# A change to a kernel

A Trainium2 kernel in raw Bass for eight cores. Each change is traced through the code before it is run; then its result is given, and at the end why.

## The inputs

From the reference program:

~~~python
kernel_name = 'mk_hybrid_d1_jaxref_r8_d144c7'
~~~

The reference program's inputs, by name, type and shape, before any split over the cores:

~~~text
L0_attn_a_x: float32 [4, 1024, 128]
L0_attn_a_ln1_w: float32 [128]
L0_attn_a_ln1_b: float32 [128]
L0_attn_a_ln2_w: float32 [128]
L0_attn_a_ln2_b: float32 [128]
L0_attn_a_time_decay: float32 [128]
L0_attn_a_time_first: float32 [128]
L0_attn_a_tmk: float32 [128]
L0_attn_a_tmv: float32 [128]
L0_attn_a_tmr: float32 [128]
L0_attn_a_att_kw: float32 [128, 128]
L0_attn_a_att_vw: float32 [128, 128]
L0_attn_a_att_rw: float32 [128, 128]
L0_attn_a_att_ow: float32 [128, 128]
L0_attn_a_f_tmk: float32 [128]
L0_attn_a_f_tmr: float32 [128]
L0_attn_a_f_kw: float32 [512, 128]
L0_attn_a_f_rw: float32 [128, 128]
L0_attn_a_f_vw: float32 [128, 512]
L0_attn_b_Wq: float32 [128, 128]
L0_attn_b_bq: float32 [128]
L0_attn_b_Wk: float32 [128, 128]
L0_attn_b_bk: float32 [128]
L0_attn_b_Wv: float32 [128, 128]
L0_attn_b_bv: float32 [128]
L0_attn_b_Wo: float32 [128, 128]
L0_attn_b_bo: float32 [128]
L0_attn_b_gamma: float32 [128]
L0_attn_b_beta: float32 [128]
L0_attn_b_rel_bias: float32 [16, 32, 32]
L0_ffn_gate: float32 [128, 8]
L0_ffn_W1: float32 [8, 128, 256]
L0_ffn_b1: float32 [8, 256]
L0_ffn_W2: float32 [8, 256, 128]
L0_ffn_b2: float32 [8, 128]
~~~

## The kernel

This version passes the check below. Parts that the changes do not touch are left out, as marked.

~~~python
from contextlib import ExitStack
import numpy as np
import concourse.bass as bass
from concourse import mybir
F32 = mybir.dt.float32
BF16 = mybir.dt.bfloat16
F32R = mybir.dt.float32r
ALU = mybir.AluOpType
ACT = mybir.ActivationFunctionType
AX = mybir.AxisListType
P = 128
CORES = 8
B, T, C = 4, 1024, 128
PER_BATCH = CORES // B
NOWN = T // PER_BATCH
SLOTS = NOWN // P
TC = 256
NT = T // TC
CH = 512
NB = T // P
FB = 4
E, HB = 8, 2
# ... lines 23 to 29 stand in the diff
REL0 = QK_ROWS
# ... lines 31 to 36 stand in the diff
GRID_SCALE = ((S - 1) / (T - 1)) ** 2
Q_PARTS = (0, 0, 0, 1, 1, 2)
K_PARTS = (0, 1, 2, 0, 1, 0)
HALVES = 2
HQ, HS = NOWN // HALVES, SLOTS // HALVES
GROUPS = [(half, g) for half in range(HALVES) for g in range(HG)]
def banks_for_maxima(half):
    first = [[(j, slot, 0, CH, 0, False)] for j in range(HG) for slot in range(HS)] if half else []
    own = [[(j, 1, half * CH, CH, 0, True)] for j in range(HG)]
    short = [[(j + i, 0, half * CH, CH // 2, i * (CH // 2), True) for i in range(2)] for j in range(0, HG, 2)]
    return first + own + short
def packs_of_scores(half):
    pairs = [[[[(j, kb + i, 0, HQ, i * HQ) for i in range(2)] for j in (j0, j0 + 1)] for j0 in range(0, HG, 2)]
             for kb in range(0, 4 * half + 2, 2)]
    last = [[[(j, 4 * half + 2 + i, P, P, (j % 2) * HQ + i * P) for j in (j0, j0 + 1) for i in range(2)]
             for j0 in range(0, HG, 2)]]
    return pairs + [last]
ITEMS = [banks_for_maxima(half) for half in range(HALVES)]
PACKS = [packs_of_scores(half) for half in range(HALVES)]
UNITS = [(u, k, i) for u, (half, _) in enumerate(GROUPS) for k, pack in enumerate(PACKS[half]) for i in range(len(pack))]
NPR = 6
PACKED = {
# ... lines 59 to 63 left out
    "rel": [("rel", NH * S), ("grid_own", NOWN)],
    "bits": [("ident16", P), ("mask_t", 2 * P), ("pick_e", E)],
# ... lines 66 to 69 left out
def build(nc, x, w, out):
    with ExitStack() as ctx:
        def sb(name, shape, dt=F32):
            return ctx.enter_context(nc.sbuf_tensor(name, shape, dt))
# ... lines 74 to 78 left out
        with ExitStack() as room:
# ... lines 80 to 82 left out
            h_hi, h_lo = (product(name, [P, T]) for name in ("h_hi", "h_lo"))
# ... lines 84 to 86 left out
        under_gated = sb("under_gated", [P, GATED_WORDS])
        under_h = sb("under_h", [P, 2 * T])
        sb("under_weights", [P, 4 * E * HB * P])
        X = sb("X", [P, T])
        XP = sb("XP", [P, T])
        H = sb("H", [P, T + 1])
        cst, at_col = {}, {}
        for group, fields in PACKED.items():
# ... lines 95 to 97 left out
            cst[group] = sb(f"c_{group}", [P, sum(n for _, n in fields)], dt)
            at = 0
            for name, n in fields:
                at_col[name] = cst[group][:, at:at + n]
                at += n
        GT = sb("GT", [P, T], BF16)
        G3 = sb("G3", [P, NB, P], BF16)
        gate_small = sb("gate_small", [P, 5, CH // P * E])
        gate_m = sb("gate_m", [P, 3, CH // P])
        b2p = sb("b2p", [P, P], BF16)
        b2t = sb("b2t", [P, P])
        SQ = [sb(f"SQ{i}", [P, TC]) for i in range(2)]
        LNL = [sb(f"LNL{i}", [P, 2, TC]) for i in range(2)]
        RS = [sb(f"RS{i}", [P, 2, TC]) for i in range(2)]
        LTMP = [sb(f"LTMP{i}", [P, TC]) for i in range(2)]
        WIDE_BUFS = [(RS[1][:].rearrange("p a n -> p (a n)"), *(t[:].rearrange("p a n -> p (a n)").unsqueeze(1)
                                                                for t in (LNL[0], RS[0])),
                      LNL[1][:].rearrange("p a n -> p (a n)"))]
        LN_BUFS = [(SQ[i][:, :], LNL[i], RS[i], LTMP[i][:, :]) for i in range(2)]
        small = sb("small", [P, 8])
# ... lines 118 to 124 stand in the diff
        def words(ap):
            return ap.bitcast(F32) if ap.dtype != F32 else ap
        space = [[under_gated[:, :], GATED_WORDS, 0],
# ... lines 128 to 134 stand in the diff
            assert used + n <= size, (where, used, n, size)
            space[where][2] += n
            return ap[:, used:used + n]
        GATED, WORK, IN_KK, IN_QU, IN_QL, IN_VS = range(6)
        w1_raw = cut(IN_QL, E * HB * P).rearrange("p (e n) -> p e n", e=E)
        w2_raw = cut(IN_QL, E * HB * P).rearrange("p (e k n) -> p e k n", e=E, k=HB)
        REL3 = [cut(IN_KK, 3 * NOWN // 2).bitcast(BF16).rearrange("p (a n) -> p a n", a=3) for _ in range(HG)]
        c_rel = cut(IN_QU, NH * S + NOWN)
        rel, grid = c_rel[:, 0:NH * S], c_rel[:, NH * S:]
        RF = [cut(IN_QU, NOWN), cut(IN_QU, NOWN), rel, grid]
# ... lines 145 to 150 stand in the diff
        def tile(t, c, first=0):
            return t[:, first + c * TC:first + (c + 1) * TC]
        def chunk(t, q):
            return t[:, q * CH:(q + 1) * CH]
        s_x = [sem(f"x{i}_loaded") for i in range(NT)]
        s_c = {g: sem(f"c_{g}_loaded") for g in PACKED}
        s_w = sem("expert_weights_loaded")
        padded = sem("h_padded")
        def load_packed(e, g):
            rows = S if g == "rel" else P
            dst = c_rel[0:S] if g == "rel" else cst[g][:, :]
            e.dma_start(dst, w[g][0:rows]).then_inc(s_c[g], 16)
        class Norm:
            def __init__(self, tag, n, src, dst, src_ready, banks, twice=False, affine=None, keep=None,
                         bank_free=None, after=None, bufs=None, width=TC, var_banks=None):
                self.width, self.var_banks = width, var_banks
                self.bufs = bufs or LN_BUFS
                self.nb = len(self.bufs)
                self.n, self.src, self.dst, self.src_ready, self.banks = n, src, dst, src_ready, banks
# ... lines 170 to 185 left out
            def pe_centre(self, e, c):
# ... lines 187 to 192 left out
                e.matmul(self.cent_ps(c), at_col["centre"], self.src(c), start=True, stop=True,
# ... lines 194 to 199 left out
            def pe_var(self, e, c):
                e.wait_ge(self.squared, self.base + c + 1)
                e.matmul(self.var_ps(c), at_col["mean"], self.bufs[c % self.nb][0], start=True, stop=True,
# ... lines 203 to 218 left out
            def dve(self, e, c):
                e.wait_ge(self.scaled, self.base + c + 1)
                dst = self.dst(c)
                _, _, factors, plain = self.bufs[c % self.nb]
                if self.affine:
                    dst = plain
                    if c >= self.nb:
                        e.wait_ge(self.affined, self.base + c - self.nb + 1)
                ins = e.tensor_tensor(dst, self.cent_ps(c), factors[:, 0, :], ALU.mult)
                if self.keep:
                    ins = e.tensor_tensor(self.keep(c), self.cent_ps(c), factors[:, 1, :], ALU.mult)
                ins.then_inc(self.normed, 1)
            def act_affine(self, e, c):
                e.wait_ge(self.normed, self.base + c + 1)
                e.activation(self.dst(c), self.bufs[c % self.nb][3], ACT.Identity, scale=vec(self.affine[0]),
# ... lines 234 to 250 left out
        class TimeMix:
            PPC, AAC, BBC = (cut(GATED, T + 1) for _ in range(3))
            EA = [cut(WORK, 4 * TC).rearrange("p (a n) -> p a n", a=4) for _ in range(2)]
            PM = [cut(WORK, TC) for _ in range(2)]
            EV = [cut(WORK, TC) for _ in range(2)]
            NV = [cut(WORK, TC) for _ in range(2)]
            SG = [cut(GATED, 2 * TC).rearrange("p (a n) -> p a n", a=2) for _ in range(2)]
            G1 = [cut(GATED, TC) for _ in range(2)]
            G3 = [cut(GATED, TC) for _ in range(2)]
            RC = [cut(GATED, TC) for _ in range(2)]
            WM = cut(IN_KK, 6 * P).rearrange("p (m h n) -> p m h n", m=3, h=2)
# ... lines 262 to 277 left out
            def dve_prepare(self, e):
# ... lines 279 to 282 left out
                e.tensor_scalar(mix1, at_col["vecs"][:, TMK:FTMR + 1], -1.0, 1.0, ALU.mult, ALU.add)\
# ... lines 284 to 286 left out
                kvr = at_col["att_kvr"].rearrange("p (m n) -> p m n", m=3)
                for m in range(3):
                    e.tensor_scalar(self.WM[:, m, 0, :], kvr[:, m, :], vec(TMK + m), None, ALU.mult)
                    last = e.tensor_scalar(self.WM[:, m, 1, :], kvr[:, m, :], mix1[:, m:m + 1], None, ALU.mult)
# ... lines 291 to 320 left out
            def dve_exponents(self, e, c):
# ... lines 322 to 327 left out
                e.tensor_tensor_scan(self.hi(self.PPC, c), negw.to_broadcast([P, TC]), self.k(c),
# ... lines 329 to 348 left out
            def dve_scans(self, e, c):
                ex = self.EA[c % 2]
                e.wait_ge(self.exped, c + 1)
                e.tensor_tensor(self.EV[c % 2], ex[:, 1, :], self.v(c), ALU.mult).then_inc(self.ev, 1)
                if c:
                    e.wait_ge(self.bb, c)
                e.tensor_tensor_scan(self.hi(self.BBC, c), ex[:, 0, :], ex[:, 1, :], self.BBC[:, c * TC:c * TC + 1],
                                     ALU.mult, ALU.add).then_inc(self.bb, 1)
# ... lines 357 to 359 left out
                e.tensor_tensor_scan(self.hi(self.AAC, c), ex[:, 0, :], self.EV[c % 2], self.AAC[:, c * TC:c * TC + 1],
                                     ALU.mult, ALU.add).then_inc(self.aa, 1)
                e.tensor_tensor(self.NV[c % 2], ex[:, 3, :], self.v(c), ALU.mult).then_inc(self.nv, 1)
            def pool_sums(self, e, c):
# ... lines 364 to 367 left out
                e.tensor_tensor(self.G3[c % 2], ex[:, 2, :], self.lo(self.BBC, c), ALU.mult).then_inc(self.den0, 1)
# ... lines 369 to 371 left out
                e.tensor_tensor(self.G1[c % 2], ex[:, 2, :], self.lo(self.AAC, c), ALU.mult).then_inc(self.g, 1)
            def dve_den(self, e, c):
                e.wait_ge(self.sig, c + 1)
                e.wait_ge(self.den, c + 1)
                e.scalar_tensor_tensor(out=self.G3[c % 2], in0=self.SG[c % 2][:, 0, :], scalar=1.0, in1=self.G3[c % 2],
                                       op0=ALU.add, op1=ALU.mult).then_inc(self.num, 1)
# ... lines 378 to 381 left out
                e.tensor_tensor(self.NV[c % 2], self.NV[c % 2], self.SG[c % 2][:, 1, :], ALU.mult).then_inc(self.numa, 1)
# ... lines 383 to 389 left out
            def dve_rw(self, e, c):
                e.wait_ge(self.inv, c + 1)
                e.wait_ge(self.numa, c + 1)
                e.tensor_tensor(self.G1[c % 2], self.NV[c % 2], self.RC[c % 2], ALU.mult).then_inc(self.rw, 1)
            def pe_out(self, e, c):
# ... lines 395 to 398 left out
                e.matmul(self.o_ps, at_col["att_ow"], self.G1[c % 2], start=True, stop=True,
# ... lines 400 to 403 left out
        class ChannelMix:
            TK = [cut(IN_KK, TC) for _ in range(2)]
            XK = [cut(IN_KK, TC) for _ in range(2)]
            RL = [cut(IN_KK, FB * TC).rearrange("p (m n) -> p m n", m=FB) for _ in range(2)]
            SG = [cut(i, 2 * TC).rearrange("p (a n) -> p a n", a=2) for i in (WORK, IN_KK)]
            LG = [cut(IN_KK, TC) for _ in range(2)]
            WR = cut(IN_KK, 2 * P).rearrange("p (h n) -> p h n", h=2)
# ... lines 411 to 417 left out
            def dve_prepare(self, e, _):
                e.wait_ge(s_c["cm"], 16)
                e.tensor_scalar(self.WR[:, 0, :], at_col["f_rw"], vec(FTMR), None, ALU.mult)
                e.tensor_scalar(self.WR[:, 1, :], at_col["f_rw"], mix1[:, 4:5], None, ALU.mult).then_inc(self.weights, 1)
            def dve_mix(self, e, c):
# ... lines 423 to 425 left out
                e.tensor_scalar(self.TK[c % 2], tile(H2, c), mix1[:, 3:4], None, ALU.mult).then_inc(self.tk, 1)
                e.wait_ge(self.tk, c + 1)
                e.scalar_tensor_tensor(out=self.XK[c % 2], in0=tile(H2, c, 1), scalar=vec(FTMK), in1=self.TK[c % 2],
                                       op0=ALU.mult, op1=ALU.add).then_inc(self.xk, 1)
            def pe_r(self, e, c):
                ln2.wait_done(e, c + 1)
                if c == 0:
                    e.wait_ge(self.weights, 1)
                    e.wait_ge(rel_read, HG)
# ... lines 435 to 440 left out
            def pe_hidden(self, e, c):
# ... lines 442 to 444 left out
                wk = at_col["f_kw"]
# ... lines 446 to 468 left out
            def dve_square(self, e, c):
                r = self.RL[c % 2][:, 0:2, :]
                e.wait_ge(self.relu, c + 1)
                e.tensor_tensor(r, r, r, ALU.mult).then_inc(self.sq_dve, 1)
            def pool_square(self, e, c):
                r = self.RL[c % 2][:, 2:4, :]
                e.wait_ge(self.relu, c + 1)
                e.tensor_tensor(r, r, r, ALU.mult).then_inc(self.sq_pool, 1)
# ... lines 477 to 479 left out
            def pe_out(self, e, c):
# ... lines 481 to 486 left out
                wv = at_col["f_vw"]
# ... lines 488 to 491 left out
            def pool_sigmoid(self, e, c):
                t = self.SG[c % 2][:, 1, :]
                e.wait_ge(self.inv, c + 1)
                e.tensor_tensor(t, t, self.LG[c % 2], ALU.mult).then_inc(self.gate, 1)
            def dve_finish(self, e, c):
# ... lines 497 to 499 left out
                e.tensor_tensor(kv, self.o_ps, sigmoid, ALU.mult).then_inc(self.kv, 1)
# ... lines 501 to 507 left out
        class Experts:
            def __init__(self, tag, h, n, ln, x_acc, y_banks, z_free, y_free, after=None, pool_steps=()):
# ... lines 510 to 521 left out
                self.q0 = after.q0 + after.nch if after else 0
# ... lines 523 to 537 left out
            def pe_logits(self, e, c):
# ... lines 539 to 542 left out
                if c == 2:
                    e.wait_ge(self.turned_s, self.q0 + 1)
                for b in (2 * c, 2 * c + 1):
                    m = e.matmul(self.lg_ps[b * P // CH][:, b * E:(b + 1) * E], self.h[:, b * P:(b + 1) * P], at_col["gate"],
# ... lines 547 to 550 left out
            def chain0(self, q):
                return (self.q0 + q) * N_GATE
            def dve_gates(self, e, i):
                q, part = divmod(i, 4)
                nb, n = CH // P, [self.chain0(q) + (0, 2, 5, 9)[part]]
# ... lines 556 to 560 left out
                earlier = at_col["earlier"].rearrange("p (e j) -> p e j", e=E).unsqueeze(1).to_broadcast([P, nb, E, E])
                each, others = PA.unsqueeze(3).to_broadcast([P, nb, E, E]), PA.unsqueeze(2).to_broadcast([P, nb, E, E])
                G = G3[:, q * nb:(q + 1) * nb, :]
                def over(t):
                    return t.unsqueeze(2).to_broadcast([P, nb, E])
# ... lines 566 to 571 left out
                if part == 0:
# ... lines 573 to 575 left out
                elif part == 1:
                    e.wait_ge(self.expd, self.q0 + q + 1)
                    e.tensor_tensor(GR, others, each, ALU.is_gt)
                    step(e.tensor_tensor, GE, others, each, ALU.is_ge)
                    step(e.tensor_tensor, GE, GE, earlier, ALU.mult)
                    step(e.tensor_tensor, GE, GE, GR, ALU.max)
                elif part == 2:
                    step(e.tensor_reduce, RK, GE, AX.X, ALU.add)
                    step(e.scalar_tensor_tensor, out=PA, in0=RK, scalar=2.0, in1=PA, op0=ALU.is_lt, op1=ALU.mult)
                    step(e.tensor_reduce, m3, PA, AX.X, ALU.add)
                    step(e.reciprocal, m4, m3)
                else:
                    e.wait_ge(self.zeroed, self.r0 + 1)
                    after_last()
                    e.tensor_tensor(PN, PA, over(m4), ALU.mult)
                    step(e.tensor_tensor, G[:, :, 0:E], PA, over(m4), ALU.mult)
# ... lines 592 to 597 left out
                assert n[0] == self.chain0(q) + (2, 5, 9, N_GATE)[part]
# ... lines 599 to 602 left out
            def pe_turn(self, e, q):
                e.wait_ge(self.parts, self.q0 + q + 1)
# ... lines 605 to 607 left out
                for i in range(4):
                    m = e.transpose(self.turn_ps[:, i * P:(i + 1) * P], G3[:, 4 * q + i, :], at_col["ident16"])
                m.then_inc(self.turned, 1)
            def dve_turned(self, e, q):
                e.wait_ge(self.turned, self.q0 + q + 1)
# ... lines 613 to 631 left out
            def pe_spread(self, e, s):
                q, ex = divmod(s, E)
                e.wait_ge(self.turned_s, self.q0 + q + 1)
                if s:
                    e.wait_ge(self.gated, self.s0 + s)
                e.matmul(self.g_ps, at_col["pick_e"][:, ex:ex + 1].to_broadcast([P, P]),
                         GT[:, q * CH:(q + 1) * CH], start=True, stop=True).then_inc(self.spread, 1)
            def act_relu(self, e, s):
# ... lines 640 to 645 left out
                for k in range(HB):
                    ins = e.activation(R[s % 2][:, k, :], self.z_ps[s % 2][:, k, :], ACT.Relu,
                                       bias=at_col["b1"][:, ex * HB + k:ex * HB + k + 1])
                ins.then_inc(self.relu, 1)
            def dve_gate(self, e, s):
# ... lines 651 to 655 left out
                for _, ks in self.cuts(s):
                    e.tensor_tensor(HGT[s % 2][:, ks, :], R[s % 2][:, ks, :],
                                    self.g_ps.unsqueeze(1).to_broadcast([P, ks.stop - ks.start, CH]),
                                    ALU.mult).then_inc(self.gated, 1)
# ... lines 660 to 771 left out
        def dve_b2(e, _):
# ... lines 773 to 778 left out
            full = at_col["b2rep"]
            step(e.tensor_copy(b2p[:, :], full))
            for k in range(2):
                step(e.scalar_tensor_tensor(out=b2t[:, :], in0=b2p[:, :], scalar=at_col["b2_at"][:, k:k + 1],
                                            in1=(full, b2t[:, :])[k], op0=ALU.mult, op1=ALU.add))
                step(e.tensor_copy(b2p[:, :], b2t[:, :]))
        rel_mm, rel_read = sem("rel_product"), sem("rel_copied")
        rel_chain, rel_done = sem("rel_chain"), sem("rel_parts")
# ... lines 787 to 793 left out
        def act_rel(e, g):
            e.wait_ge(rel_mm, g + 1 if g < 2 else HG)
            e.activation(RF[g], bank[rel_bank[g]], ACT.Copy, scale=GRID_SCALE).then_inc(rel_read, 1)
        def pool_rel(e, g):
            f, p3 = RF[g], REL3[g]
            e.wait_ge(rel_read, g + 1)
            e.tensor_scalar(p3[:, 0, :], f, 1.0, 1.0, ALU.mult, ALU.mult).then_inc(rel_chain, 1)
            e.wait_ge(rel_chain, 3 * g + 1)
            e.tensor_tensor(f, f, p3[:, 0, :], ALU.subtract).then_inc(rel_chain, 1)
            e.wait_ge(rel_chain, 3 * g + 2)
            e.tensor_scalar(p3[:, 1, :], f, 1.0, 1.0, ALU.mult, ALU.mult).then_inc(rel_chain, 1)
            e.wait_ge(rel_chain, 3 * g + 3)
            e.tensor_tensor(p3[:, 2, :], f, p3[:, 1, :], ALU.subtract).then_inc(rel_done, 1)
        PR = [under_gated[:, i * 2 * CH:(i + 1) * 2 * CH].rearrange("p (a n) -> p a n", a=2) for i in range(NPR)]
        wk_space = work[:].rearrange("p a b c -> p (a b c)")
        wk_used = [0]
        def cut_work(n, dt=F32):
            a = wk_space[:, wk_used[0]:wk_used[0] + n]
            wk_used[0] += n
            assert wk_used[0] <= 4 * HB * CH
            return a if dt == F32 else a.bitcast(dt)
# ... lines 815 to 823 stand in the diff
        ATT = [b[:, CH // 2:].rearrange("p (s c) -> p s c", s=HS) for _, b in in_h]
        Q3 = [cst[g][:, 0:3 * HQ // 2].bitcast(BF16).rearrange("p (a n) -> p a n", a=3) for g in ("tm", "cm")]
        XO, HO = XP[:, 0:NOWN], XP[:, NOWN:T]
        KF = XP[:, 0:CH]
        QF = [HO[:, (1 - h) * HQ:(2 - h) * HQ] for h in range(HALVES)]
        OS = [X[:, i * CH:i * CH + HQ] for i in range(2)]
        ATTT = H[:, 0:NOWN]
        a_names = ("own_h", "own_x", "k_mm", "k_hi", "k_split", "q_mm", "q_f32", "q_split", "vs", "prep", "v_mm", "q0_ld", "q_ld", "q1_ld", "q2_ld",
                   "k_ld", "u_ld", "rel_ld", "key_rows", "ready", "free", "n3", "n3c", "mxt", "scores", "exps", "pv",
                   "os", "rc", "att_done", "bqs")
        A = {n: sem(f"at_{n}") for n in a_names}
        nm_ld = [sem(f"at_max_rows{u}_loaded") for u in range(len(GROUPS))]
        PARTS = 4
        MAX_LATER = 2
        CHAIN, RATE = 9, 2.7
        pieces = [(u, i) for u, (half, _) in enumerate(GROUPS) for i in range(len(ITEMS[half]))]
        last_piece = [max(n for n, (v, _) in enumerate(pieces) if v == u) for u in range(len(GROUPS))]
        last_unit = [max(n for n, (v, _, _) in enumerate(UNITS) if v == u) for u in range(len(GROUPS))]
        entry = {0: [("norm", 1), ("own", 1)], 2: [("keys", 1)], 4: [("queries", 1)], 6: [("values", 0)], 9: [("values", 1)],
                 13: [("bias", 0)]}
        events, made, late_maxima = [], [0], []
        def make_pieces(upto):
            while made[0] < min(upto, len(pieces)):
# ... lines 847 to 851 left out
                for u, at in enumerate(last_piece):
                    for i in range(PARTS):
                        if n == at + 1 + i // 2 or final and at + 1 + i // 2 > n:
                            events.append(("part", u, i))
# ... lines 856 to 863 left out
        done_with = {half: max(u for u, (h, _) in enumerate(GROUPS) if h == half) for half in range(HALVES)}
# ... lines 865 to 879 left out
            for half, u in done_with.items():
                if n - 6 == last_unit[u]:
                    events.append(("turn_att", u, half))
                if n - 7 == last_unit[u]:
                    events.append(("proj", u, half))
        RINGED = ("piece", "max", "keys", "queries", "bias", "turn_out", "turn_att", "proj")
        RING = (0, 4, 5)
        numbered, n = [], 0
        for ev in events:
            numbered.append((*ev, n))
            n += ev[0] in RINGED
        item_of = {ev[:3]: ev[3] for ev in numbered}
        pack_no = {}
        for u, k, _ in UNITS:
            pack_no.setdefault((u, k), len(pack_no))
        unit_no = {unit: n for n, unit in enumerate(UNITS)}
# ... lines 896 to 901 stand in the diff
            rows = [slice(REL0 + p * SW, REL0 + (p + 1) * SW) for p in range(3)]
# ... lines 903 to 917 stand in the diff
            ln3.wait_normed(e, NT)
            e.memset(VS[:, :, VG:VG + 32], 0.0)
            e.memset(VS[:, :, 0:VG].rearrange("p g (k w) -> p g k w", w=VW)[:, :, :, D:VW], 1.0).then_inc(A["prep"], 1)
        own = at_col["own"]
        def blend(e, dst, src, chunks, signal):
            d = dst.rearrange("p (s n) -> p s n", n=P)
            two = src.rearrange("p (s two n) -> p s two n", two=2, n=P)
            e.tensor_scalar(d, two[:, :, 0, :], own[:, 0:1], None, ALU.mult).then_inc(signal, 1)
            e.wait_ge(signal, 2 * chunks + 1)
            e.scalar_tensor_tensor(out=d, in0=two[:, :, 1, :], scalar=own[:, 1:2], in1=d, op0=ALU.mult,
                                   op1=ALU.add).then_inc(signal, 1)
        def dve_own(e, h):
            ln4.wait_done(e, h + 1)
            if h == 0:
                e.wait_ge(s_c["at"], 16)
            else:
                e.wait_ge(A["q_split"], 3)
            blend(e, HO[:, h * HQ:(h + 1) * HQ], H[:, h * CH:(h + 1) * CH], h, A["own_h"])
        other_x = cut_work(NOWN).rearrange("p (s n) -> p s n", n=P)
        def pool_own_x(e):
# ... lines 938 to 941 left out
            e.tensor_scalar(d, two[:, :, 0, :], own[:, 0:1], 1.0, ALU.mult, ALU.mult).then_inc(A["own_x"], 1)
            e.tensor_scalar(other_x, two[:, :, 1, :], own[:, 1:2], 1.0, ALU.mult, ALU.mult).then_inc(A["own_x"], 1)
            e.wait_ge(A["own_x"], 2)
            e.tensor_tensor(d, d, other_x, ALU.add).then_inc(A["own_x"], 1)
        wq = at_col["wqkv"].rearrange("p (m n) -> p m n", m=3)
# ... lines 947 to 964 left out
        def pe_queries(e, h, ps=q_first, made=A["q_mm"]):
            e.wait_ge(A["own_h"], 2 * (h + 1))
            e.matmul(ps[:, 0:HQ], wq[:, 0, :], HO[:, h * HQ:(h + 1) * HQ], start=True, stop=True).then_inc(made, 1)
        def act_queries(e, h, ps=q_first, made=(A["q_mm"], 1)):
# ... lines 969 to 971 left out
            e.activation(Q3[h][:, 0, :], ps[:, 0:HQ], ACT.Identity, bias=bqs, scale=SCALE)
            e.activation(QF[h], ps[:, 0:HQ], ACT.Identity, bias=bqs, scale=SCALE).then_inc(A["q_f32"], 1)
# ... lines 974 to 981 left out
        def pe_values(e, h):
            if h:
                e.wait_ge(A["vs"], 1)
            for i in range(NB // HALVES):
                b = h * NB // HALVES + i
# ... lines 987 to 989 left out
        def act_values(e, h):
            e.wait_ge(A["prep"], 1)
            e.wait_ge(A["v_mm"], h + 1)
            for i in range(NB // HALVES):
                b = h * NB // HALVES + i
                dst = VS[:, :, b * HG * VW:(b + 1) * HG * VW].rearrange("p g (j w) -> p g j w", w=VW)[:, :, :, 0:D]
                src = PVB[:, i * P:(i + 1) * P].rearrange("p (g j d) -> p g j d", g=HG, j=HG)
                ins = e.activation(dst, src, ACT.Copy)
            ins.then_inc(A["vs"], 1)
        bias_out = small[:, 7:8]
        def sp_keys(e, h):
            if h == 0:
                e.wait_ge(A["key_rows"], 16)
            for p in range(3):
                if p == 0:
                    e.wait_ge(A["k_hi"], h + 1)
                else:
                    e.wait_ge(A["k_split"], 3 * h + p + 1)
# ... lines 1008 to 1013 stand in the diff
            else:
                e.wait_ge(A["q_split"], 3 * h + p + 1)
# ... lines 1016 to 1041 stand in the diff
            e.wait_ge(A["q2_ld"], 16 * 2)
            e.wait_ge(f1.gated, f1.steps)
            e.wait_ge(A["k_split"], 1)
            e.wait_ge(A["q_f32"], 1)
            for kind, u, arg, no in numbered:
                half, g = GROUPS[u]
                if kind in RINGED:
                    bk = bank[RING[no % len(RING)]]
                    if no >= len(RING):
                        e.wait_ge(A["free"], no - len(RING) + 1)
                if kind == "piece":
                    if (half, g, arg) == (1, 0, 0):
                        e.wait_ge(A["k_ld"], 16 * 12)
                        e.wait_ge(A["q1_ld"], 16 * 6)
                        e.wait_ge(A["u_ld"], 16 * 6)
                    for j, slot, k0, n, c0, _ in ITEMS[half][arg]:
                        m = e.matmul(bk[:, c0:c0 + n], query_columns(half, g, j, k0 >= CH, slot * P, P)[0:MAX0],
                                     KK[0:MAX0, g, j, k0:k0 + n], start=True, stop=True, skip_group_check=True)
# ... lines 1060 to 1066 stand in the diff
                    pe_queries(e, arg, bk, A["ready"])
                elif kind == "values":
                    pe_values(e, arg)
                elif kind == "bias":
                    e.matmul(bk[:, 0:1], at_col["wo"], vec(BV), start=True, stop=True).then_inc(A["ready"], 1)
                elif kind == "scores":
                    no_unit, b = arg
                    _, k, i = UNITS[no_unit]
                    if b == 0 and no_unit == first_unit[u]:
                        e.wait_ge(nm_ld[u], 16 * (1 + half))
                    if b == 0 and no_unit >= 2:
                        e.wait_ge(A["exps"], no_unit - 1)
                    ps = s_ps[no_unit % 2][:, b, :]
                    for j, kb, q0, n, c0 in PACKS[half][k][i][b]:
                        masked = kb >= 4 * half
                        m = e.matmul(ps[:, c0:c0 + n], KK[0:ROWS, g, j, kb * P:(kb + 1) * P],
                                     query_columns(half, g, j, kb >= 4, q0, n)[0:ROWS], start=True, stop=not masked,
                                     skip_group_check=True)
                        if masked:
                            m = e.matmul(ps[:, c0:c0 + P], at_col["ident16"],
                                         at_col["mask_t"][:, (kb % 2) * P:(kb % 2 + 1) * P], start=False, stop=True,
                                         skip_group_check=True)
                    m.then_inc(A["scores"], 1)
                elif kind == "pv":
# ... lines 1091 to 1096 left out
                    parts = [(i, b, *part) for i, unit in enumerate(pack) for b, bk in enumerate(unit) for part in bk]
                    for i, b, j, kb, q0, n, c0 in sorted(parts, key=lambda p: (p[3], p[2])):
                        v0 = (kb * HG + j) * VW
                        m = e.matmul(PVB[32 * j:32 * j + 32, q0:q0 + n], VS[:, g, v0:v0 + 32],
# ... lines 1101 to 1103 left out
                elif kind == "turn_out":
                    e.wait_ge(A["os"], u + 1)
                    for i in range(HS):
                        m = e.transpose(bk[:, i * P:(i + 1) * P], OS[u % 2][:, i * P:(i + 1) * P], at_col["ident"])
                    m.then_inc(A["ready"], 1)
                elif kind == "turn_att":
                    e.wait_ge(A["free"], item_of["turn_out", u, 0] + 1)
                    for i in range(HS):
                        m = e.transpose(bk[:, i * P:(i + 1) * P], ATT[half][:, i, :], at_col["ident"])
                    m.then_inc(A["ready"], 1)
                elif kind == "proj":
                    e.wait_ge(A["free"], item_of["turn_att", u, half] + 1)
                    e.matmul(bk[:, 0:HQ], at_col["wo"], ATTT[:, half * HQ:(half + 1) * HQ], start=True, stop=True)\
                        .then_inc(A["ready"], 1)
        def dve_attention(e):
            for kind, u, arg, no in numbered:
                half, g = GROUPS[u]
                if kind in RINGED:
                    bk = bank[RING[no % len(RING)]]
                    e.wait_ge(A["ready"], no + 1)
                if kind == "piece":
                    for i, (j, slot, k0, n, c0, masked) in enumerate(ITEMS[half][arg]):
                        dst = (NU if k0 >= CH else NM)[u % 2][:, slot, j:j + 1]
                        if masked:
                            if no >= 2:
                                e.wait_ge(A["free"], no - 1)
                            ins = e.tensor_tensor_reduce(dump[no % 2][i][:, 0:n], bk[:, c0:c0 + n], at_col["mask"][:, CH - n:],
                                                         1.0, 1e8 * NEG, ALU.add, ALU.max, dst)
                        else:
                            ins = e.tensor_reduce(dst, bk[:, c0:c0 + n], AX.X, ALU.max)
                    ins.then_inc(A["free"], 1)
                elif kind == "part":
                    dve_max_part(e, u, arg)
                elif kind == "norm":
                    ln4.dve(e, arg)
                elif kind == "own":
                    dve_own(e, arg)
                elif kind == "keys":
                    dve_keys(e, arg, bk)
                    e.sem_inc(A["free"], 1)
                elif kind == "queries":
                    dve_queries(e, arg)
                    e.sem_inc(A["free"], 1)
                elif kind == "bias":
                    e.tensor_tensor(bias_out, bk[:, 0:1], vec(BO), ALU.add).then_inc(A["free"], 1)
# ... lines 1149 to 1155 stand in the diff
                    v = bk[:, 0:HQ].rearrange("p (s j w) -> p s j w", s=HS, j=HG)
                    e.reciprocal(RCP[u % 2].unsqueeze(3), v[:, :, :, D:VW]).then_inc(A["rc"], 1)
                    e.wait_ge(A["rc"], u + 1)
                    o = ATT[half][:, :, g * 32:(g + 1) * 32].rearrange("p s (j d) -> p s j d", j=HG)
                    e.tensor_tensor(o, v[:, :, :, 0:D], RCP[u % 2].unsqueeze(3).to_broadcast([P, HS, HG, D]),
                                    ALU.mult).then_inc(A["free"], 1)
                elif kind == "turn_att":
                    e.tensor_copy(ATTT[:, half * HQ:(half + 1) * HQ], bk[:, 0:HQ]).then_inc(A["free"], 1)
                elif kind == "proj":
                    e.wait_ge(A["own_x"], 3)
                    e.scalar_tensor_tensor(out=tile(XO, half), in0=bk[:, 0:HQ], scalar=bias_out, in1=tile(XO, half),
                                           op0=ALU.add, op1=ALU.add).then_inc(A["att_done"], 1)
                    e.wait_ge(A["att_done"], 1 + sum(v < u for v in done_with.values()))
# ... lines 1169 to 1176 stand in the diff
                e.wait_ge(A["free"], last_item[u] + 1)
                if u >= 2:
                    e.wait_ge(A["mxt"], u - 1)
                if GROUPS[u][0]:
                    e.tensor_tensor(nm, nm, nu, ALU.max).then_inc(n3c, 1)
# ... lines 1182 to 1190 stand in the diff
        last_item = [item_of["piece", u, len(ITEMS[half]) - 1] for u, (half, _) in enumerate(GROUPS)]
        def act_attention(e):
            for kind, u, arg, no in numbered:
                if kind == "keys":
                    act_keys(e, arg, bank[RING[no % len(RING)]], (A["ready"], no + 1))
                elif kind == "queries":
                    act_queries(e, arg, bank[RING[no % len(RING)]], (A["ready"], no + 1))
                elif kind == "values":
                    act_values(e, arg)
                elif kind == "scores" and arg[1] == 1:
                    n = arg[0]
                    e.wait_ge(A["scores"], 2 * (n + 1))
                    if n >= NPR:
                        e.wait_ge(A["pv"], pack_no[UNITS[n - NPR][:2]] + 1)
                    e.activation(PR[n % NPR], s_ps[n % 2][:, :, :], ACT.Exp).then_inc(A["exps"], 1)
                elif kind == "copy_out":
                    half = GROUPS[u][0]
# ... lines 1208 to 1210 left out
                    if u >= 2:
                        e.wait_ge(A["ready"], item_of["turn_out", u - 2, 0] + 1)
                    e.activation(OS[u % 2], PVB[:, 0:HQ], ACT.Copy).then_inc(A["os"], 1)
# ... lines 1214 to 1221 left out
        f1 = Experts("f1", XP[:, :], T, ln3, X[:, :], (1, 0),
                     lambda e, s: e.wait_ge((tm.added, cm.relu)[s], NT),
                     lambda e, q: (ln2, ln3)[q].wait_normed(e, NT))
        ln4 = Norm("ln4", HALVES, lambda c: chunk(X, c), lambda c: chunk(H, c), lambda e, c: e.wait_ge(f1.added, c + 1),
                   (1, 6), twice=True, affine=(GAM, BET), after=ln1, bufs=WIDE_BUFS, width=CH, var_banks=(5, 7))
        ln5 = Norm("ln5", NOWN // TC, lambda c: tile(XO, c), lambda c: tile(X, c),
                   lambda e, c: e.wait_ge(A["att_done"], c + 1), (1, 2), after=ln3)
        f2 = Experts("f2", X[:, 0:NOWN], NOWN, ln5, XO, (0,), lambda e, s: ln5.wait_normed(e, NOWN // TC),
                     lambda e, q: ln5.wait_normed(e, NOWN // TC), after=f1, pool_steps=(5, 6))
        stored = sem("stored")
        @block.sync
        def _(e):
# ... lines 1234 to 1252 left out
            e.wait_ge(f2.added, f2.q0 + 1)
# ... lines 1254 to 1260 left out
        def _(e):
# ... lines 1262 to 1285 left out
            for c in range(NOWN // TC):
# ... lines 1287 to 1290 left out
        def _(e):
# ... lines 1292 to 1300 left out
            for g in range(HG):
# ... lines 1302 to 1307 left out
            for c in range(NOWN // TC):
                f2.pool_lo(e, c)
            f2.pool_hid_lo(e)
            e.wait_ge(A["q1_ld"], 16 * 6)
        @block.tensor
        def _(e):
# ... lines 1314 to 1331 left out
            for c in range(NOWN // TC):
# ... lines 1333 to 1335 left out
        def _(e):
# ... lines 1337 to 1352 left out
            for c in range(NOWN // TC):
                ln5.dve(e, c)
            for part in range(4):
                f2.dve_gates(e, part)
            f2.dve(e)
            f2.dve_add(e, 0)
def bf16_bits(a):
    return (np.ascontiguousarray(a, dtype=np.float32).view(np.uint32) >> 16).astype(np.uint16)
def grid_rows():
    k = (T - 1) // (S - 1)
    m = np.zeros((T, S), np.float32)
    for n in range(T - 1):
        m[n, n // k] += k - n % k
        m[n, min(n // k + 1, S - 1)] += n % k
    return m
def own_rows(s):
    return np.concatenate([np.arange(P) + (PER_BATCH * i + s) * P for i in range(SLOTS)])
def shape_constants(s):
    eye = np.eye(P, dtype=np.float32)
    pick_e = np.zeros((P, E), np.float32)
    for p in range(3):
        pick_e[p * E:(p + 1) * E] = np.eye(E)
    b2_at = np.zeros((P, 2), np.float32)
    b2_at[24:32] = (-1, -1)
    b2_at[32:48] = (-1, 0)
    two = np.where(np.arange(2 * P)[None, :] > (np.arange(P) + s * P)[:, None], NEG, 0.0).astype(np.float32)
# ... lines 1379 to 1389 stand in the diff
        "own": np.tile(np.array([1 - s, s], np.float32), (P, 1)),
        "grid_own": np.ascontiguousarray(m[own_rows(s)].T),
        "ident16": bf16_bits(eye), "pick_e": bf16_bits(pick_e),
        "mask_t": bf16_bits(np.concatenate([two[:, :P].T, two[:, P:].T], axis=1)),
        "key_rows": bf16_bits(keys),
    }
def layouts(inp):
    a = {k: np.asarray(v) for k, v in inp.items()}
    def by_width(m):
        return m.reshape(NH, D, -1).transpose(1, 0, 2).reshape(m.shape)
    def side(*parts):
        return np.concatenate(parts, axis=1)
    A, Bt, F = "L0_attn_a_", "L0_attn_b_", "L0_ffn_"
    consts = np.tile(np.array([EPS, EPS * EPS, 1.0, 0.0, 0.0], np.float32), (P, 1))
    vecs = [a[A + k] for k in VECS] + [a[Bt + k] for k in ("gamma", "beta", "bo")] \
        + [by_width(a[Bt + k]) for k in ("bq", "bk")] + [a[Bt + "bv"]]
    return {
        "vecs": side(np.stack(vecs, axis=1), consts),
        "att_kvr": side(a[A + "att_kw"].T, a[A + "att_vw"].T, a[A + "att_rw"].T),
        "att_ow": a[A + "att_ow"].T,
        "f_kw": a[A + "f_kw"].T,
        "f_rw": a[A + "f_rw"].T,
        "f_vw": a[A + "f_vw"].T.reshape(FB, P, C).transpose(1, 0, 2).reshape(P, FB * C),
        "gate": a[F + "gate"],
        "b1": a[F + "b1"].reshape(E * HB, P).T,
        "b2rep": np.concatenate([a[F + "b2"]] * 6 + [np.zeros((P - 6 * E, C), np.float32)], axis=0),
        "wqkv": side(by_width(a[Bt + "Wq"]).T, by_width(a[Bt + "Wk"]).T, a[Bt + "Wv"].T),
        "wo": a[Bt + "Wo"].T,
        "rel": a[Bt + "rel_bias"].reshape(HG, HG, S, S).transpose(2, 0, 3, 1).reshape(S, NH * S),
        "W1": np.ascontiguousarray(a[F + "W1"].transpose(1, 0, 2)),
        "W2": np.ascontiguousarray(a[F + "W2"].reshape(E, HB, P, C).transpose(2, 0, 1, 3)),
    }
def core_inputs(inputs):
    t = layouts(inputs)
    x = np.asarray(inputs["L0_attn_a_x"])
    cores = []
    for core in range(CORES):
        b, s = divmod(core, PER_BATCH)
        v = {**t, **shape_constants(s)}
        m = {g: np.ascontiguousarray(np.concatenate([v[name] for name, _ in fields], axis=1))
             for g, fields in PACKED.items()}
        m["W1"], m["W2"], m["key_rows"] = v["W1"], v["W2"], v["key_rows"]
        m["x"] = np.ascontiguousarray(x[b].T)
        cores.append({f"in_{k}": a for k, a in m.items()})
    return cores
def kernel(**inputs):
# ... lines 1436 to 1440 left out
    for name, v in maps[0].items():
        ap = nc.dram_tensor(name, v.shape, mybir.dt.from_np(v.dtype), kind="ExternalInput").ap()
        aps[name[3:]] = ap.bitcast(BF16) if v.dtype == np.uint16 else ap
    out = nc.dram_tensor("out", (C, NOWN), F32, kind="ExternalOutput").ap()
# ... lines 1445 to 1447 left out
    y = np.stack([r.results[c]["out"].T for c in range(CORES)])
    y = y.reshape(B, PER_BATCH, SLOTS, P, C).transpose(0, 2, 1, 3, 4)
    return np.ascontiguousarray(y).reshape(B, T, C)
~~~

## The check

Each version is built for the chip and then run in the instruction-level simulator with its race detector on. The run must end, and the outputs must be finite and agree with the reference within bounds. A version can fail by a data race, a semaphore race, a deadlock, NaN or inf, wrong values, a read of memory that it has not written, or a refusal by the build. The simulator fills memory that was never written with NaN and refuses most reads of bytes that still belong to an earlier tile. The race detector takes semaphore waits and drains, with what follows from them, as order. Queue order serves between TensorE's matmuls and transposes, except in the row-tile case below; on another engine it does not order a compute instruction's write after an earlier compute instruction's read, whatever the distance. It also counts as data races, when nothing orders them, two engines on one PSUM bank and 32-partition quadrant, reads included; two matmuls from different row tiles of one tiling mode into one bank and quadrant; and two Pool instructions in which different Q7 cores both read or both write the same 16 partitions, the cores being counted from each operand's start partition. A wait on an engine's compute instruction covers its earlier compute instructions. Most reads of SBUF or PSUM bytes last written under another tensor's name are refused, padding included.

## Change 1, to the kernel above

~~~diff
--- before.py
+++ after.py
@@ -23,7 +23,7 @@
 NH, D = 16, 8
 HG = 4
 S = 32
-SW = 17
+SW = 20
 EPS = 1e-5
 NEG = -1.0e30
 QK_ROWS = 6 * D
@@ -31,6 +31,7 @@
 MAX0 = REL0 + 3 * SW
 MAX_PARTS = 2
 ROWS = MAX0 + MAX_PARTS
+KEY_ROWS = 64
 VW = D + 1
 VG = NB * HG * VW
 SCALE = D ** -0.5
@@ -118,7 +119,7 @@
         negw, mix1, bqs = small[:, 0:1], small[:, 1:6], small[:, 6:7]
         work = sb("work", [P, 4, HB, CH])
         HGT, R = [work[:, i] for i in (0, 1)], [work[:, i] for i in (2, 3)]
-        QL = sb("QL", [P, HALVES, HG, HG, HQ], BF16)
+        QL = sb("QL", [P, HG, HG, NOWN], BF16)
         QU = sb("QU", [P, HG, HG, HQ], BF16)
         KK = sb("KK", [P, HG, HG, T], BF16)
         VS = sb("VS", [P, HG, VG + 32])
@@ -128,7 +129,7 @@
                  [work[:].rearrange("p a b c -> p (a b c)"), 4 * HB * CH, 0],
                  [words(KK[:].rearrange("p a b c -> p (a b c)")), HG * HG * T // 2, 0],
                  [words(QU[:].rearrange("p a b c -> p (a b c)")), HG * HG * NOWN // 4, 0],
-                 [words(QL[:].rearrange("p h a b c -> p (h a b c)")), HG * HG * NOWN // 2, 0],
+                 [words(QL[:].rearrange("p a b c -> p (a b c)")), HG * HG * NOWN // 2, 0],
                  [VS[:].rearrange("p a b -> p (a b)"), HG * (VG + 32), 0]]
         def cut(where, n):
             ap, size, used = space[where]
@@ -145,6 +146,7 @@
         H2 = cut(IN_VS, T + 1)
         LN2_BUFS = (under_h[:, T // 2:T // 2 + TC], under_h[:, T + T // 2:T + T // 2 + TC].unsqueeze(1),
                     under_h[:, T + T // 2 + TC:2 * T].unsqueeze(1), under_h[:, T // 2 + TC:T])
+        sb('pad', [P, 2000])
         block = ctx.enter_context(nc.Block())
         def vec(i):
             return at_col["vecs"][:, i:i + 1]
@@ -815,9 +817,9 @@
         dump = [[cut_work(CH // 2, BF16) for _ in range(2)] for _ in range(2)]
         NM = [cut_work(HS * HG).rearrange("p (s j) -> p s j", s=HS) for _ in range(2)]
         NU = [cut_work(HS * HG).rearrange("p (s j) -> p s j", s=HS) for _ in range(2)]
-        NMAX = MAX_PARTS * HG * HS
-        N3 = [cut_work(NMAX // 2, BF16) for _ in range(2)]
-        MXT = [cut_work(P // 2, BF16) for _ in range(2)]
+        NMAX = MAX_PARTS * HG
+        N3 = [cut_work(HS * NMAX // 2, BF16).rearrange("p (s r) -> p s r", s=HS) for _ in range(2)]
+        MXT = [cut_work(HQ // 2, BF16) for _ in range(2)]
         RCP = [cut_work(HS * HG).rearrange("p (s j) -> p s j", s=HS) for _ in range(2)]
         in_h = [[under_h[:, T * i + q * CH:T * i + (q + 1) * CH] for i in range(2)] for q in range(HALVES)]
         K3 = [[a[:, 0:CH // 2].bitcast(BF16), a[:, CH // 2:].bitcast(BF16), b[:, 0:CH // 2].bitcast(BF16)] for a, b in in_h]
@@ -896,6 +898,7 @@
         PVB = bank[1]
         s_ps = (pair[1], pair[3])
         k_first, q_first = bank[5], bank[1]
+        REL_LOADS = 16 * 2 * 3 * HG
         def sp_attention_early(e):
             ln3.wait_normed(e, NT)
             e.wait_ge(w_split, NWP)
@@ -903,15 +906,11 @@
             for g in range(HG):
                 e.wait_ge(rel_done, g + 1)
                 for p in range(3):
-                    for h in range(HALVES):
-                        e.dma_start(QL[rows[p], h, g, :, :], REL3[g][0:SW * HG, p, h * HQ:(h + 1) * HQ])\
-                            .then_inc(A["rel_ld"], 16)
-            for g in range(HG):
-                for p in range(3):
+                    e.dma_start(QL[rows[p], g, :, :], REL3[g][0:SW * HG, p, :]).then_inc(A["rel_ld"], 16)
                     e.dma_start(QU[rows[p], g, :, :], REL3[g][(S - SW) * HG:, p, HQ:]).then_inc(A["rel_ld"], 16)
-            e.wait_ge(A["rel_ld"], 16 * 9 * HG)
-            keys = KK[REL0:ROWS, :, :, :].rearrange("p a b n -> p (a b) n")
-            e.dma_start(keys, w["key_rows"].unsqueeze(1).to_broadcast([3 * SW + MAX_PARTS, NH, T])).then_inc(A["key_rows"], 16)
+            e.wait_ge(A["rel_ld"], REL_LOADS)
+            keys = KK[REL0:REL0 + KEY_ROWS, :, :, :].rearrange("p a b n -> p (a b) n")
+            e.dma_start(keys, w["key_rows"].unsqueeze(1).to_broadcast([KEY_ROWS, NH, T])).then_inc(A["key_rows"], 16)
         def act_attention_early(e):
             e.activation(bqs, vec(BQ), ACT.Copy, scale=SCALE).then_inc(A["bqs"], 1)
         def pool_attention_early(e):
@@ -1008,6 +1007,8 @@
                 for r in [r for r in range(6) if K_PARTS[r] == p]:
                     dst = KK[r * D:(r + 1) * D].rearrange("p a b n -> p (a b) n")[:, :, h * CH:(h + 1) * CH]
                     e.dma_start(dst, K3[h][p]).then_inc(A["k_ld"], 16)
+        def lower_queries(h):
+            return QL[:, :, :, h * HQ:(h + 1) * HQ]
         def query_rows(e, h, p, dst, loaded):
             if p == 0:
                 e.wait_ge(A["q_f32"], h + 1)
@@ -1016,26 +1017,26 @@
             for r in [r for r in range(6) if Q_PARTS[r] == p]:
                 e.dma_start(dst[r * D:(r + 1) * D].rearrange("p a b n -> p (a b) n"), Q3[h][:, p, :]).then_inc(loaded, 16)
         def act_query_rows(e):
-            query_rows(e, 0, 0, QL[:, 0], A["q0_ld"])
+            query_rows(e, 0, 0, lower_queries(0), A["q0_ld"])
         def pool_queries(e):
-            query_rows(e, 0, 2, QL[:, 0], A["q_ld"])
+            query_rows(e, 0, 2, lower_queries(0), A["q_ld"])
             for p in range(3):
-                query_rows(e, 1, p, QL[:, 1], A["q1_ld"])
+                query_rows(e, 1, p, lower_queries(1), A["q1_ld"])
         def sp_queries(e):
-            query_rows(e, 0, 1, QL[:, 0], A["q2_ld"])
+            query_rows(e, 0, 1, lower_queries(0), A["q2_ld"])
         def sp_upper_queries(e):
             for p in range(3):
                 query_rows(e, 1, p, QU, A["u_ld"])
         def sp_maxima(e, u):
             half, g = GROUPS[u]
             e.wait_ge(A["mxt"], u + 1)
-            for dst in (QL[MAX0:ROWS, half, g], QU[MAX0:ROWS, g])[:1 + half]:
-                e.dma_start(dst.rearrange("p j n -> p (j n)"), MXT[u % 2][0:NMAX, :]).then_inc(nm_ld[u], 16)
+            for dst in (lower_queries(half)[MAX0:ROWS, g], QU[MAX0:ROWS, g])[:1 + half]:
+                e.dma_start(dst, MXT[u % 2][0:NMAX, :]).then_inc(nm_ld[u], 16)
         def query_columns(half, g, j, upper, q0, n):
-            return (QU[:, g, j] if upper else QL[:, half, g, j])[:, q0:q0 + n]
+            return (QU[:, g, j] if upper else lower_queries(half)[:, g, j])[:, q0:q0 + n]
         def pe_attention(e):
             e.wait_ge(A["key_rows"], 16)
-            e.wait_ge(A["rel_ld"], 16 * 9 * HG)
+            e.wait_ge(A["rel_ld"], REL_LOADS)
             e.wait_ge(A["k_ld"], 16 * 6)
             e.wait_ge(A["q0_ld"], 16 * 3)
             e.wait_ge(A["q_ld"], 16)
@@ -1060,7 +1061,9 @@
                     m.then_inc(A["ready"], 1)
                 elif kind == "max":
                     e.wait_ge(A["n3"], u + 1)
-                    e.transpose(bk.bitcast(BF16)[0:NMAX, 0:P], N3[u % 2][:, :], at_col["ident16"]).then_inc(A["ready"], 1)
+                    for i in range(HS):
+                        m = e.transpose(bk.bitcast(BF16)[0:NMAX, i * P:(i + 1) * P], N3[u % 2][:, i, :], at_col["ident16"])
+                    m.then_inc(A["ready"], 1)
                 elif kind == "keys":
                     pe_keys(e, arg, bk, A["ready"])
                 elif kind == "queries":
@@ -1149,7 +1152,7 @@
                 elif kind == "max":
                     if u >= 2:
                         e.wait_ge(nm_ld[u - 2], 16 * (1 + GROUPS[u - 2][0]))
-                    e.tensor_copy(MXT[u % 2][0:NMAX, :], bk.bitcast(BF16)[0:NMAX, 0:P]).then_inc(A["mxt"], 1)
+                    e.tensor_copy(MXT[u % 2][0:NMAX, :], bk.bitcast(BF16)[0:NMAX, 0:HQ]).then_inc(A["mxt"], 1)
                     e.wait_ge(A["mxt"], u + 1)
                     e.sem_inc(A["free"], 1)
                 elif kind == "turn_out":
@@ -1169,8 +1172,7 @@
                     e.sem_inc(A["free"], 1)
         def dve_max_part(e, u, i):
             nm, nu, n3, n3c = NM[u % 2], NU[u % 2], N3[u % 2], A["n3c"]
-            by_head = nm.rearrange("p s j -> p j s")
-            part = [n3[:, k * HG * HS:(k + 1) * HG * HS].rearrange("p (j s) -> p j s", j=HG) for k in range(MAX_PARTS)]
+            part = [n3[:, :, k * HG:(k + 1) * HG] for k in range(MAX_PARTS)]
             if i:
                 e.wait_ge(n3c, (PARTS - 1) * u + i)
             if i == 0:
@@ -1182,9 +1184,9 @@
                 else:
                     e.sem_inc(n3c, 1)
             elif i == 1:
-                e.tensor_scalar(part[0], by_head, -1.0, None, ALU.mult).then_inc(n3c, 1)
+                e.tensor_scalar(part[0], nm, -1.0, None, ALU.mult).then_inc(n3c, 1)
             elif i == 2:
-                e.scalar_tensor_tensor(out=part[1], in0=by_head, scalar=-1.0, in1=part[0], op0=ALU.mult,
+                e.scalar_tensor_tensor(out=part[1], in0=nm, scalar=-1.0, in1=part[0], op0=ALU.mult,
                                        op1=ALU.subtract).then_inc(n3c, 1)
             else:
                 e.sem_inc(A["n3"], 1)
@@ -1379,11 +1381,11 @@
     mask = np.zeros((P, CH), np.float32)
     mask[:, CH - 2 * P:] = two
     m = grid_rows()
-    keys = np.zeros((3 * SW + MAX_PARTS, T), np.float32)
+    keys = np.zeros((KEY_ROWS, T), np.float32)
     for p in range(3):
         keys[p * SW:(p + 1) * SW, :T // 2] = m[:T // 2, :SW].T
         keys[p * SW:(p + 1) * SW, T // 2:] = m[T // 2:, S - SW:].T
-    keys[3 * SW:] = 1.0
+    keys[3 * SW:3 * SW + MAX_PARTS] = 1.0
     return {
         "centre": eye - np.float32(1.0 / C), "mean": np.full((P, P), 1.0 / C, np.float32), "ident": eye,
         "earlier": np.tile(np.tril(np.ones((E, E), np.float32), -1).reshape(1, E * E), (P, 1)), "b2_at": b2_at, "mask": mask,
~~~

### Trace

1. The diff in order.
- `SW` goes from 17 to 20, so `MAX0` becomes 48+60=108 and `ROWS` 110. `KEY_ROWS = 64` is new.
- `QL` becomes `[P, HG, HG, NOWN]` BF16, and its `words(...)` view follows.
- `sb('pad', [P, 2000])` is new.
- `NMAX` becomes 8, `N3` gets shape [P, 2, 8], and `MXT` takes 128 words each.
- `REL_LOADS` is new. The rel loads of `QL` and `QU` are merged into one loop, and the key load covers 64 rows.
- `lower_queries(h)` replaces `QL[:, h]` in the query loads, `sp_maxima` and `query_columns`.
- Kind "max" uses two transposes, and the copy is 256 wide.
- `dve_max_part` drops `by_head`.
- The host `keys` array gets 64 rows.

2. `SW`: `grid_rows` has k = 1023//31 = 33. Lower keys n<512 use columns up to 511//33+1 = 16, inside 0..19. Upper keys start at column 512//33 = 15, inside 12..31. `REL3[g][0:SW*HG]` is partitions 0..79 and `(S-SW)*HG` = 48 gives 48..127, so each is 80 rows for 20x4 destinations. The extra columns meet zero grid weights. Values hold.

3. Key rows: `KK[48:112]` receives 64 rows and the host supplies 64, with ones at rows 60..61, which are partitions 108..109. Matmuls read `KK[0:ROWS]` = 0..109. Partitions 110 and 111 are written and not read. `QL` and `QU` rows 0..47 come from the queries, 48..107 from rel, and 108..109 from the maxima. The first-stage piece reads only `[0:MAX0]`. No row is left unwritten.

4. `QL` size: 4*4*512 BF16 is 4096 words, equal to the stated `HG * HG * NOWN // 2`. The raw weights cut 2048+2048 = 4096, which fits. In `query_rows`, the slice merges "(a b)" with strides 2048 and 512, so the merge stays regular: destination [8,16,256] against source [128,256].

5. Maxima. Does the new row order agree? `part[k] = n3[:, :, k*HG:(k+1)*HG]` puts (k,j) at r = 4k+j for each s. Transpose i writes `[0:8, i*128:(i+1)*128]`; i=0 fills bytes 0..255 and i=1 bytes 256..511 of the bank. Runs are even and 4-byte aligned, as the Trainium skill's PSUM page asks of a 2-byte transpose, which also never accumulates. The copy takes `[0:8, 0:256]`, and the DMA goes [8,256] to [2,4,256], so r=4k+j lands on partition 108+k, head j, with query column s*128+q. That is the order `query_columns` uses. `m.then_inc(A["ready"], 1)` still increments once, after the second transpose. `mxt` and `nm_ld` counts do not change. This closes.

6. Work space in words: dumps 4*256 = 1024; `NM`, `NU`, `N3` and `RCP` 16 each = 64; `MXT` 256; `other_x` 512. The sum is 1856 of 4096. `pad` adds 8000 bytes. The named tensors come to roughly 47,000 words, about 189 KB, and about 197 KB with the pad, against about 213 KB usable. The exact total cannot be formed because `PACKED` and `GATED_WORDS` are left out, but the visible margin is more than 5 KiB.

7. `REL_LOADS` = 16*2*3*4 = 384. The merged loop issues 12 `QL` and 12 `QU` DMAs, 24*16 = 384. Both waiters ask for the full total, so the count is right.

8. Order of the merged loop. Formerly the `QU` loads sat in a second loop, reached only after SP had passed `e.wait_ge(rel_done, g + 1)` for g=3. Now trip g=0 waits for `rel_done` 1 and at once issues the DMA to `QU[rows[p], 0, :, :]`. What lives in those bytes? `c_rel = cut(IN_QU, NH * S + NOWN)` takes words 0..1023: `rel` 0..511 and `grid` 512..1023. `RF = [cut(IN_QU, NOWN), cut(IN_QU, NOWN), rel, grid]` gives RF[0] 1024..1535, RF[1] 1536..2047, RF[2] 0..511, RF[3] 512..1023. `QU[:, g]` is 4*256 BF16 = 512 words at 512g.

9. Trips by hand. g=0: the DMA writes words 0..511 on partitions 48..107, which is RF[2], needed by `pool_rel` for g=2. g=1: it writes 512..1023, RF[3], under `rel_done` 2. g=2 writes RF[0] and g=3 writes RF[1], both finished by then. So only the first two trips are exposed. `pool_rel(e, 2)` reads `f`, rewrites it with `e.tensor_tensor(f, f, p3[:, 0, :], ALU.subtract)` and reads it twice more, signalling `rel_done` 3 only at its end. `rel_done` 1 and 2 say nothing of that.

10. Can another wait cover it? SP first passes `ln3.wait_normed(e, NT)` and `w_split`. `ChannelMix.pe_r` waits `rel_read` for HG, so the Scalar copies into `RF` and the matmul reads of `rel` and `grid` precede ln3. They are covered. Pool's chain is different: ln3 covers it if all `pool_rel` calls precede the last ChannelMix work on Pool's queue, and `w_split` covers it if it follows them. Pool's schedule is largely left out, including the body of `for g in range(HG)`. Its visible tail has that loop close before the f2 steps, and the per-g `rel_done` waits after ln3 point to chains still running then. No printed line covers g=2 and g=3.

11. If the race stands, damage goes beyond the detector: the DMA puts BF16 rel parts into fp32 RF[2] while Pool splits it, or Pool's subtraction rewrites `QU` rows 48..107 after the load. The Trainium skill's DMA page gives order only by completion semaphores, and the only Pool signal SP waits on in this loop is too low.

12. Weighing: layout, counts, transposes and space close. The one open fault is the `QU` load at g=0 against Pool's later use of RF[2], and at g=1 against RF[3]. The forecast is a data race, with remaining doubt from the unprinted Pool order, which could make the ln3 wait cover it.

Verdict before the run: it fails with a data race (chance of passing: 17 in 100).

### Result

The version failed with a data race.

~~~text
RaceCondition: Single-core race (core 0)
READ(QU) without proper synchronization with prior op WRITE(QU) that updates at_rel_ld to 32, but this READ only waited on at_rel_ld >= 0. The prior op is SDMA packets on HWDGE queue of SP (qSPDynamicHW) engines 0,1,2,3,4,5,6,7,8,9 (#14 on engine 0).
Prior Instruction I-69 :  SP DMACopy out=[dt.bfloat16@QU_set+196608:[[4096, 20], [256, 4], [1, 256]]] in=[dt.bfloat16@KK_set+786688:[[16384, 80], [1, 1], [1, 256]]] queue=qSPDynamicHW mode=Copy oob_is_err=True cce_op=AluOpType.bypass single_packet=False ant_dge_precooked=False  update:S[at_rel_ld]+=16
Current Instruction I-850 :  PL TensorScalarPtr wait:S[rel_copied]>=3 out=[dt.bfloat16@KK_set+3072:[[16384, 128], [1, 512]]] in=[dt.float32@QU_set:[[2048, 128], [1, 512]], 1, 1] op0=AluOpType.mult reverse0=False op1=AluOpType.mult reverse1=False apply_transpose=False is_tensor_scalar_addr=False is_scalar_tensor_tensor=False is_tensor_tensor_scan=False negate_second_output=False  update:S[rel_chain]++1
~~~

## Trying a fix

Step 9 found it. `at_rel_ld` 32 and `QU_set+196608` (48*4096) mark I-69 as the g=0, p=0 `QU` load of the merged loop. I-850, waiting `rel_copied` >= 3, is `pool_rel(e, 2)` reading RF[2]. Every `QU` load must follow `rel_done` HG.

~~~diff
--- before.py
+++ after.py
@@ -908,4 +908,6 @@
                 for p in range(3):
                     e.dma_start(QL[rows[p], g, :, :], REL3[g][0:SW * HG, p, :]).then_inc(A["rel_ld"], 16)
+            for g in range(HG):
+                for p in range(3):
                     e.dma_start(QU[rows[p], g, :, :], REL3[g][(S - SW) * HG:, p, HQ:]).then_inc(A["rel_ld"], 16)
             e.wait_ge(A["rel_ld"], REL_LOADS)
~~~

SP now passes `rel_done` 1 to 4 before its first `QU` load, so both RF[2] and RF[3] are finished when the loads of g=0 and g=1 overwrite them. The `QL` loads keep their waits for each g, and the total stays 12+12 loads, or 384. The remaining risk is a second fault that the race hid, in the merged `QL` layout, the two maxima transposes or the space; the trace found none there. Chance of passing: 88 in 100.

The patched version passed the check.

The run confirms that the second `g` loop closes the race. It does not prove the `RF[3]` case alone, and the patched version was not run on a chip. The patch cures the fault but gives up the merged loop. "Every `QU` load must follow `rel_done` HG" is too strong: g=0 and g=2 need only count 3. A wait for HG before the merged loop would also serve, and would hold back the early `QL` loads.

## Why change 1 failed

The deciding rule is the code's semaphore counts: a load may overwrite bytes last used by another engine's compute instruction only after a wait that covers that use, and `rel_done` 1 or 2 says nothing of `pool_rel` for g=2 and g=3. The earlier kernel had the same overlay, but its `QU` loads stood in a second loop, behind `rel_done` 4.

A chip could be harmed: if the load lands first, it puts bf16 parts into fp32 data that Pool has yet to split, and the Trainium skill's DMA page gives a kernel author only semaphore waits as DMA order.

The trace in hindsight. The forecast was right. Step 8, with the word ranges of `RF` and `QU[:, g]`, and step 9, with the g=0 trip, decided it. The 384 of `REL_LOADS`, the 1856 work words and the 80 rows all recount.

Step 10 rested on Pool's left-out schedule and inferred from the `rel_done` waits that the chains still ran. The result settles that doubt for g=2: neither `ln3.wait_normed` nor `w_split` orders `pool_rel(e, 2)` before the load. The exposure at g=1 was not reported. The space total in step 6 was an estimate, and the build did accept the kernel. The trace named no second fault, and the patched version, with the rest of the change in place, showed none.

To carry over. When DMA loops are merged or moved, list what else is cut from each destination's bytes, and check that the wait before each trip covers the last user of those bytes, not only the producer of that trip's source.
